# A change to a kernel

A Trainium2 kernel in raw Bass. Each change is traced through the code before it is run; then its result is given, and at the end why.

## The inputs

From the reference program:

~~~python
kernel_name = 'mk_hybrid_d1_jaxref_r8_0b7c15'
~~~

The reference program's inputs, by name, type and shape:

~~~text
L0_attn_a_hidden_states: float32 [8, 512, 128]
L0_attn_a_Wq: float32 [128, 1024]
L0_attn_a_Wk: float32 [128, 1024]
L0_attn_a_Wv: float32 [128, 1024]
L0_attn_a_Wo: float32 [1024, 128]
L0_attn_a_rel_bias_table: float32 [32, 16]
L0_attn_b_Wq: float32 [128, 128]
L0_attn_b_bq: float32 [128]
L0_attn_b_Wk: float32 [128, 128]
L0_attn_b_bk: float32 [128]
L0_attn_b_Wv: float32 [128, 128]
L0_attn_b_bv: float32 [128]
L0_attn_b_dist_emb: float32 [255, 8]
L0_attn_b_Wo: float32 [128, 128]
L0_attn_b_bo: float32 [128]
L0_attn_b_ln_gamma: float32 [128]
L0_attn_b_ln_beta: float32 [128]
L0_ffn_wqkv: float32 [2, 128, 1536]
L0_ffn_q_scale: float32 [2, 64]
L0_ffn_k_scale: float32 [2, 64]
L0_ffn_wo: float32 [2, 512, 128]
L0_ffn_ln_g: float32 [2, 128]
L0_ffn_ln_b: float32 [2, 128]
L0_ffn_w1: float32 [2, 128, 682]
L0_ffn_b1: float32 [2, 682]
L0_ffn_w2: float32 [2, 341, 128]
L0_ffn_b2: float32 [2, 128]
~~~

## The kernel

This version passes the check below. Parts that the changes do not touch are left out, as marked.

~~~python
from contextlib import ExitStack
import numpy as np
import concourse.bass as bass
from concourse import mybir
ALU = mybir.AluOpType
ACT = mybir.ActivationFunctionType
AX = mybir.AxisListType
F32 = mybir.dt.float32
I32 = mybir.dt.int32
P = 128
BATCH, SEQ, DIM = 8, 512, 128
LT = SEQ // P
NT = BATCH * LT
# ... lines 14 to 17 left out
BUCKETS = 32
TABLE_W = SEQ + (LT - 1) * P
DIST_W = 2 * SEQ
HF, DF = 8, 64
INNER = HF * DF
PAIRS_F = HF // 2
WINDOW = 64
KEYS = P + WINDOW
HID = 341
CHUNKS = [(0, 128), (128, 128), (256, HID - 256)]
# ... lines 28 to 30 left out
LN_EPS = 1e-5
L2_EPS = 1e-24
HB, DB = 16, 8
DIST_B = 255
SPLIT_ORDER = ([0, 0, 1, 1, 0, 2], [0, 1, 0, 1, 2, 0])
# ... lines 36 to 46 left out
def program(nc, arg):
    stack = ExitStack()
    phase = ExitStack()
    def sem(name):
        return stack.enter_context(nc.semaphore(name))
# ... lines 52 to 57 left out
    def starting(name, n):
        s = sem(name)
        START[s] = n
        return s
# ... lines 62 to 65 left out
    ident = keep("ident", [P, P])
    ps = stack.enter_context(nc.psum_tensor("ps", [P, 8, 512], F32))
    x_loaded, out_stored = sem("x_loaded"), sem("out_stored")
    ident_ready, phase_done = sem("ident_ready"), sem("phase_done")
    residual_added, gate = sem("residual_added"), sem("gate")
# ... lines 71 to 80 left out
    RSQRT_STEPS = 10
# ... lines 82 to 86 left out
    def rsqrt(dve, out, v, t, step, at):
        nc.vector.tensor_scalar(out.bitcast(I32), v.bitcast(I32), -0.5, 1597463007.0,
                                ALU.mult, ALU.add).then_inc(step, 1)
        for k in range(3):
            dve.wait_ge(step, at + 1 + 3 * k)
            nc.vector.tensor_tensor(t[0], out, out, ALU.mult).then_inc(step, 1)
            dve.wait_ge(step, at + 2 + 3 * k)
            nc.vector.scalar_tensor_tensor(t[1], t[0], -0.5, v, ALU.mult, ALU.mult).then_inc(step, 1)
            dve.wait_ge(step, at + 3 + 3 * k)
            nc.vector.scalar_tensor_tensor(out, t[1], 1.5, out, ALU.add, ALU.mult).then_inc(step, 1)
        dve.wait_ge(step, at + RSQRT_STEPS)
    def vector_ln(dve, k, kt=None, src=None, eps=LN_EPS):
        src = xs if src is None else src
        with dve.Fori(0, BATCH // 2) as bb:
            for q in range(2):
# ... lines 102 to 113 left out
                at = i * (RSQRT_STEPS + 1)
# ... lines 115 to 145 left out
    def sb(name, shape, dt=F32):
        return phase.enter_context(nc.sbuf_tensor(name, shape, dt))
# ... lines 148 to 226 left out
    def tensor_attn_a(pe):
# ... lines 228 to 261 left out
        def mix_values(u, par, lt):
# ... lines 263 to 273 left out
        def row_scales(u, par, busy):
# ... lines 275 to 327 left out
    def scalar_attn_a(act):
# ... lines 329 to 349 left out
        def step(s, par, first, last):
            if not last:
                move_q(s + 1, 1 - par)
            for a in range(8):
# ... lines 354 to 359 left out
                if a % 2 == 1:
                    out, src, place, use = moved_probs(s, a)
                    place.wait_full(act, use)
                    nc.scalar.activation(out, src, ACT.Copy).then_inc(place.emptied, 1)
# ... lines 364 to 370 left out
    def vector_attn_a(dve):
# ... lines 372 to 374 left out
        def bias_and_min(u, par, a):
# ... lines 376 to 381 left out
            dve.sem_inc(gate, 1)
            z = TABLE_W - SEQ - lt * P
            nc.vector.tensor_tensor_reduce(out=a_s[:, r, :], in0=ps[:, h, :], in1=a_table[:, par, h, z:z + SEQ],
                                           scale=1.0, scalar=BIG, op0=ALU.add, op1=ALU.min,
# ... lines 386 to 389 left out
        def move_out(u, par):
# ... lines 391 to 393 left out
            nc.vector.tensor_tensor(a_oT[:, :], ps[:, 4 + par, :], a_scale[:, :], ALU.mult).then_inc(a_oT_moved, 1)
        def add_to_x(u):
            dve.wait_ge(a_out_full, u + 1)
            dve.wait_ge(a_x_added, u + 1)
            rows = xs[:, bass.ts(u // PAIRS_A, LT), :].rearrange("p t d -> p (t d)")
            nc.vector.tensor_tensor(rows, rows, ps[:, QV_BANK, :], ALU.add).then_inc(a_x_added, 1)
        def step(s, par, first, last):
            if not last:
                move_k(s + 1, 1 - par)
            for a in range(8):
                if a < 7:
                    bias_and_min(s, par, a + 1)
                elif not last:
                    bias_and_min(s + 1, 1 - par, 0)
                if a % 2 == 0:
                    out, src, place, use = moved_probs(s, a)
                    place.wait_full(dve, use)
                    nc.vector.tensor_copy(out, src).then_inc(place.emptied, 1)
# ... lines 412 to 427 left out
    f_wqkv = sb("f_wqkv", [P, 3 * INNER])
    f_wo = sb("f_wo", [P, PAIRS_F, DIM])
    f_w1 = sb("f_w1", [P, 2 * HID])
    f_w2 = sb("f_w2", [P, 3, DIM])
    f_ln = sb("f_ln", [P, 2])
    f_b1 = sb("f_b1", [P, 2, 3])
    f_b2 = sb("f_b2", [P, DIM])
    f_gain = sb("f_gain", [P, 2, DF])
    f_angle = sb("f_angle", [P, 2, LT, 2, DF])
    f_cs = sb("f_cs", [P, 2, LT, 2, DF])
    f_mask = sb("f_mask", [P, 2, KEYS])
# ... lines 439 to 447 stand in the diff
    f_qk = sb("f_qk", [P, 2 * INNER])
    f_qT = sb("f_qT", [P, 2, PAIRS_F, P])
    f_kT = sb("f_kT", [P, PAIRS_F, WINDOW + SEQ])
    f_v = sb("f_v", [P, 2, INNER])
    f_vb = sb("f_vb", [P, 2, INNER])
    f_s = sb("f_s", [P, 2, 2, KEYS])
    f_min = sb("f_min", [P, 2, 2])
    f_p = sb("f_p", [P, 2, 2, KEYS])
    f_sum = sb("f_sum", [P, 2, HF])
    f_rsum = sb("f_rsum", [P, 2, HF])
    f_pT = sb("f_pT", [P, 2, 4, P])
    f_scale = sb("f_scale", [P, SEQ])
    f_oT = sb("f_oT", [P, SEQ])
# ... lines 461 to 469 stand in the diff
    f_hid = sb("f_hid", [P, 3, P])
# ... lines 471 to 515 stand in the diff
            before(l, layer)
            ffn_layer(eng, layer, step)
            if after is not None:
                after(layer)
            barrier(eng, layer + F_BARRIER[call])
    def sync_ffn_const(sp):
        sp.dma_start(f_angle[:, 0, :, :, :], arg["rotary"][0]).then_inc(f_const_loaded, 16)
        sp.dma_start(f_angle[:, 1, :, :, :], arg["rotary"][1]).then_inc(f_const_loaded, 16)
        sp.dma_start(f_mask[:, :, :], arg["window_mask"]).then_inc(f_const_loaded, 16)
    def sync_ffn(sp, call):
# ... lines 526 to 532 stand in the diff
            sp.dma_start(f_wo[:, :, :], arg["L0_ffn_wo"][l].rearrange("(c p) n -> p c n", p=P)).then_inc(done, 16)
            sp.dma_start(f_w1[:, :], arg["L0_ffn_w1"][l]).then_inc(done, 16)
            for c, (at, w) in enumerate(CHUNKS):
                sp.dma_start(f_w2[0:w, c, :], arg["L0_ffn_w2"][l, at:at + w, :]).then_inc(done, 16)
                for half in range(2):
                    sp.dma_start(f_b1[0:w, half, c:c + 1],
                                 arg["L0_ffn_b1"][l, half * HID + at:half * HID + at + w].unsqueeze(1)).then_inc(done, 16)
            sp.dma_start(f_ln[:, 0:1], arg["L0_ffn_ln_g"][l].unsqueeze(1)).then_inc(done, 16)
            sp.dma_start(f_ln[:, 1:2], arg["L0_ffn_ln_b"][l].unsqueeze(1)).then_inc(done, 16)
            sp.dma_start(f_b2[:, :], arg["L0_ffn_b2"][l].unsqueeze(0).broadcast_to([P, DIM])).then_inc(done, 16)
# ... lines 543 to 549 stand in the diff
            hold(sp, f_pv, a.g * 4 + 4)
            sp.dma_start(f_vb[0:WINDOW, 1 - a.par, :], f_v[WINDOW:P, a.par, :]).then_inc(f_vb_loaded[1 - a.par], 16)
        def after(layer):
            for q in range(2):
                hold(sp, f_vb_loaded[q], (layer + 1) * (8 * NT) + 16)
# ... lines 555 to 563 stand in the diff
            for h in range(2):
                swap = slice((1 - h) * 32, (1 - h) * 32 + 32)
                nc.gpsimd.tensor_tensor(f_cs[:, 0, :, :, h * 32:h * 32 + 32], f_angle[:, 0, :, :, h * 32:h * 32 + 32],
                                        f_gain[:, :, h * 32:h * 32 + 32].unsqueeze(1).broadcast_to([P, LT, 2, 32]),
                                        ALU.mult).then_inc(f_tabled, 1)
# ... lines 569 to 583 stand in the diff
                nc.gpsimd.tensor_tensor(f_rot[:, :], f_rc[:, :], f_rs[:, :], ALU.add).then_inc(f_rotated, 1)
                pool.wait_ge(f_rotated, a.g + 2)
                pool.wait_ge(f_rn_ready, a.g + 1)
# ... lines 587 to 606 stand in the diff
            r = i % 2
            pe.wait_ge(f_exped, b.g * 8 + 2 * i + 6)
            pe.wait_ge(f_pT_moved, b.g * 4 + i + 1)
            for h in range(2):
                nc.tensor.transpose(ps[:, 4, h * P:(h + 1) * P], f_p[:, r, h, WINDOW:KEYS], ident[:, :])
                last = nc.tensor.transpose(ps[0:WINDOW, 4, (2 + h) * P:(3 + h) * P], f_p[:, r, h, 0:WINDOW], ident[:, :])
            last.then_inc(f_pT_full, 1)
        def mix_values(b, i):
            if i == 0:
                pe.wait_ge(f_v_moved, b.g + 1)
                pe.wait_ge(f_vb_loaded[b.par], b.g * 8 + (16 if b.par == 0 else 24))
                pe.wait_ge(f_oT_moved, b.g + 1)
            pe.wait_ge(f_pT_moved, b.g * 4 + i + 2)
            for n, vals in enumerate((f_v, f_vb)):
                for h in range(2):
                    c = (2 * i + h) * DF
# ... lines 623 to 718 stand in the diff
                act.wait_ge(f_inverted, b.g + 1)
            act.wait_ge(f_pT_full, b.g * 4 + i + 1)
            for h in range(2):
# ... lines 722 to 747 stand in the diff
                if a.par == 0:
                    act.wait_ge(f_vb_loaded[1], a.g * 8 + 16)
                else:
                    act.wait_ge(f_vb_loaded[0], a.g * 8 + 8)
                copy(f_v[:, a.par, :], ps[:, V, :], f_v_moved)
            if b is not None:
                exps(b, 1)
                move_probs(b, 1)
# ... lines 756 to 788 stand in the diff
            dve.wait_ge(f_scored, b.g * 4 + i + 1)
# ... lines 790 to 796 stand in the diff
        def move_probs(b, i):
            dve.wait_ge(f_pT_full, b.g * 4 + i + 3)
# ... lines 799 to 864 stand in the diff
                nc.vector.tensor_copy(f_kT[:, :, WINDOW + a.lt * P:WINDOW + (a.lt + 1) * P],
                                      ps[:, 1, :].rearrange("p (i l) -> p i l", l=P)).then_inc(f_kT_moved, 1)
# ... lines 867 to 879 stand in the diff
    UNITS_B = BATCH * HB // QB
    STACK = 6 * DB
    WIN = SEQ + P
    EW = 2 * SEQ
    BF16 = mybir.dt.bfloat16
    split_dram = nc.dram_tensor("split_qk", [BATCH, 2, 3, P, SEQ], BF16).ap()
    stack_dram = nc.dram_tensor("stack_qk", [UNITS_B, 2, STACK, QB, SEQ], BF16).ap()
    rel_dram = [nc.dram_tensor("rel_q", [BATCH, LT, HB, P, WIN], F32).ap(),
                nc.dram_tensor("rel_k", [BATCH, LT, HB, P, WIN], F32).ap()]
    b_v_all = sb("b_v_all", [P, NT, DIM])
    b_wo = sb("b_wo", [P, HB // QB, DIM])
# ... lines 891 to 900 left out
    b_w = sbs("b_w", [P, 3, DIM])
    b_col = sbs("b_col", [P, 2])
    b_colq = sbs("b_colq", [P, 1])
    b_bv = sbs("b_bv", [P, DIM])
    b_bo = sbs("b_bo", [P, DIM])
# ... lines 906 to 916 left out
    def sync_b_prep(sp):
        done = b_const_loaded
        sp.wait_ge(b_pads, 2)
        for n in range(2):
            for c in range(2):
                sp.dma_start(b_onehot[:, n, c, :], arg["emb_onehot"][n, c * P:(c + 1) * P, :]).then_inc(done, 16)
        for g in range(6):
            sp.dma_start(b_emb[:, 0, g, :], arg["L0_attn_b_dist_emb"][0:P, :]).then_inc(done, 16)
            sp.dma_start(b_emb[0:DIST_B - P, 1, g, :], arg["L0_attn_b_dist_emb"][P:DIST_B, :]).then_inc(done, 16)
        sp.dma_start(b_pick[:, :, :], arg["stack_pick"]).then_inc(done, 16)
        for n, w in enumerate(("L0_attn_b_Wq", "L0_attn_b_Wk", "L0_attn_b_Wv")):
            sp.dma_start(b_w[:, n, :], arg[w]).then_inc(done, 16)
        for n, w in enumerate(("L0_attn_b_bq", "L0_attn_b_bk")):
            sp.dma_start(b_col[:, n:n + 1], arg[w].unsqueeze(1)).then_inc(done, 16)
        sp.dma_start(b_bv[:, :], arg["L0_attn_b_bv"].unsqueeze(0).broadcast_to([P, DIM])).then_inc(done, 16)
        sp.dma_start(b_bo[:, :], arg["L0_attn_b_bo"].unsqueeze(0).broadcast_to([P, DIM])).then_inc(done, 16)
        for h in range(QB):
            sp.dma_start(b_wo[32 * h:32 * h + DB, :, :],
                         arg["L0_attn_b_Wo"].rearrange("(q h c) n -> h c q n", h=QB, c=DB)[h]).then_inc(done, 16)
# ... lines 936 to 939 left out
    def tensor_b_prep(pe):
        pe.wait_ge(b_const_loaded, 16 * B_CONST)
        for n in range(2):
            for half in range(2):
                for c in range(2):
                    last = nc.tensor.matmul(ps[0:STACK, 2 * n + half, :], b_emb[:, c, :, :].rearrange("p g c -> p (g c)"),
                                            b_onehot[:, n, c, half * 512:(half + 1) * 512], start=(c == 0), stop=(c == 1))
            last.then_inc(b_e_full, 1)
    def vector_b_prep(dve):
# ... lines 949 to 956 left out
        for n in range(2):
# ... lines 958 to 965 left out
            for k in (1, 2):
                out = b_e[:, n, :] if k == 2 else b_e32[:, 1, :]
                src = b_e32[:, 0, :] if k == 1 else b_e32[:, 1, :]
# ... lines 969 to 973 left out
    def sync_b0(sp):
        def step(b, q, i):
            hold(sp, b_v_moved, b + 1)
            sp.dma_start(b_in[:, q, :], b_yT[:, bass.ts(b, SEQ)]).then_inc(b_in_loaded[q], 16)
            hold(sp, b_split, b * 3 + 9)
            for n in range(2):
                sp.dma_start(split_dram[b, n].rearrange("s p t -> p s t"),
                             b_spl[:, q, :, n * SEQ:(n + 1) * SEQ]).then_inc(b_split_stored[q], 16)
# ... lines 982 to 986 left out
        def step(b, q, i):
            pe.wait_ge(b_in_loaded[q], i * 16 + 16)
            pe.wait_ge(b_qk_moved, b * 2 + 2)
            pe.wait_ge(b_v_moved, b + 1)
            for n in range(2):
                nc.tensor.matmul(ps[:, 4 * q + n, :], b_w[:, n, :], b_in[:, q, :], start=True, stop=True)
            for rt in range(LT):
                last = nc.tensor.matmul(ps[:, 4 * q + 2, rt * P:(rt + 1) * P], b_in[:, q, rt * P:(rt + 1) * P],
                                        b_w[:, 2, :], start=True, stop=True)
            last.then_inc(b_proj_full, 1)
        b0_loop(pe, step)
    def scalar_b0(act):
        act.wait_ge(b_const_loaded, 16 * B_CONST)
        act.wait_ge(b_e_step, 1)
        def step(b, q, i):
# ... lines 1002 to 1005 left out
            nc.scalar.activation(b_qk32[:, q, SEQ:2 * SEQ], ps[:, 4 * q + 1, :], ACT.Identity,
                                 bias=b_col[:, 1:2]).then_inc(b_qk_moved, 1)
# ... lines 1008 to 1014 left out
    def pool_b0(pool):
        def step(b, q, i):
            for k in range(2):
                pool.wait_ge(b_split, b * 3 + 7 + k)
                src = b_qk32[:, q, :] if k == 0 else b_res[:, q, 0, :]
                nc.gpsimd.tensor_tensor(b_res[:, q, k, :], src, b_spl[:, q, k, :], ALU.subtract).then_inc(b_resid, 1)
        b0_loop(pool, step)
    def vector_b0(dve):
        def step(b, q, i):
            dve.wait_ge(b_proj_full, b + 1)
            nc.vector.tensor_tensor(b_v_all[:, bass.ts(b, LT), :], ps[:, 4 * q + 2, :].rearrange("p (t d) -> p t d", t=LT),
                                    b_bv[:, :].unsqueeze(1).broadcast_to([P, LT, DIM]), ALU.add).then_inc(b_v_moved, 1)
# ... lines 1027 to 1042 left out
    def sync_b1_loads(pool):
        def step(u, q, i):
            hold(pool, b_st_stored[q], i * 32 + 32)
            hold(pool, b_rel_full[0], u * 16 + 16)
            hold(pool, b_rel_full[1], u * 16 + 16)
            for n in range(2):
                for g in range(6):
                    at = (n * 3 + SPLIT_ORDER[n][g]) * (P * SEQ)
                    src = bass.AP(split_dram.tensor, (u // QB) * (6 * P * SEQ) + (u % QB) * (QB * DB * SEQ) + at,
                                  [[SEQ, DB], [DB * SEQ, QB], [1, SEQ]])
                    pool.dma_start(b_st[n][DB * g:DB * g + DB, q, :, :], src).then_inc(b_st_loaded[q], 16)
        unit_loop(pool, step)
    def sync_b1(sp):
        def step(u, q, i):
            hold(sp, b_st_loaded[q], i * 192 + 192)
            for n in range(2):
                sp.dma_start(stack_dram[u, n], b_st[n][:, q, :, :]).then_inc(b_st_stored[q], 16)
            for lt in range(LT):
                for n in range(2):
                    hold(sp, b_rel_moved[n], u * 16 + (lt * QB + QB + 2))
                    dst = bass.AP(rel_dram[n].tensor,
                                  (u // QB) * (LT * HB * P * WIN) + (u % QB) * (QB * P * WIN) + lt * (HB * P * WIN),
                                  [[WIN, P], [P * WIN, QB], [1, WIN]])
                    sp.dma_start(dst, b_stage[n][:, lt % 2, :, :]).then_inc(b_rel_stored[n][lt % 2], 16)
# ... lines 1067 to 1071 left out
    def tensor_b1(pe):
        def step(u, q, i):
            pe.wait_ge(b_st_loaded[q], i * 192 + 192)
            for lt in range(LT):
                at = EW - WIN - lt * P
                for h in range(QB):
                    for n in range(2):
                        bank = 4 * n + 2 * (h % 2)
# ... lines 1080 to 1085 left out
    def moves_b1(eng, n, move):
        def step(u, q, i):
            for lt in range(LT):
                eng.wait_ge(b_rel_stored[n][lt % 2], u * 32 + (16 * (lt // 2) + 16))
                for h in range(QB):
                    bank = 4 * n + 2 * (h % 2)
                    eng.wait_ge(b_rel_full[n], u * 16 + (lt * QB + h + 33))
                    move(b_stage[n][:, lt % 2, h, :], ps[:, bank:bank + 2, :].rearrange("p b n -> p (b n)")[:, 0:WIN])\
                        .then_inc(b_rel_moved[n], 1)
# ... lines 1095 to 1128 left out
    def pool_b2(pool):
        nc.gpsimd.memset(c_v[:, :, :, :, :], 0.0).then_inc(c_pad, 1)
        pool.wait_ge(c_pad, 1)
        def step(u, q, i):
# ... lines 1133 to 1135 left out
            for rt in range(LT):
                src = bass.AP(rel_dram[1].tensor, (u // QB) * (LT * HB * P * WIN) + (u % QB) * (QB * P * WIN)
# ... lines 1138 to 1145 left out
    def sync_b2(sp):
        def step(u, q, i):
            for lt in range(LT):
                hold(sp, c_biased, u * TILES + (QB * lt + 4))
                src = bass.AP(rel_dram[0].tensor, (u // QB) * (LT * HB * P * WIN) + (u % QB) * (QB * P * WIN)
                              + (lt * HB * P * WIN + P - 1), [[WIN - 1, P], [P * WIN, QB], [1, SEQ]])
                sp.dma_start(c_rq[:, lt % 2, :, :], src).then_inc(c_rq_loaded[lt % 2], 16)
        unit_loop(sp, step)
    def tensor_b2(pe):
# ... lines 1155 to 1172 left out
        def mix_values(u, q, lt):
# ... lines 1174 to 1183 left out
        def row_scales(u, q):
            pe.wait_ge(c_inverted, u + 1)
            pe.wait_ge(c_scale_moved, u + 1)
            for lt in range(LT):
                for h in range(QB):
                    a = lt * QB + h
                    last = nc.tensor.matmul(ps[32 * h:32 * h + 32, 6, lt * P:(lt + 1) * P],
                                            c_rsum[:, q, a:a + 1].broadcast_to([P, 32]), ident[:, :],
                                            start=True, stop=True)
            last.then_inc(c_scale_full, 1)
# ... lines 1194 to 1225 left out
    def scalar_b2(act):
# ... lines 1227 to 1236 left out
        def step(s, q, first, last):
            for a in range(TILES):
# ... lines 1239 to 1242 left out
                if a % 2 == 1:
                    out, src = moved_probs_b(a)
# ... lines 1245 to 1251 left out
    def vector_b2(dve):
# ... lines 1253 to 1275 left out
        def step(s, q, first, last):
            for a in range(TILES):
# ... lines 1278 to 1281 left out
                if a % 2 == 0:
                    out, src = moved_probs_b(a)
# ... lines 1284 to 1305 left out
        def step(b, q, i):
            gain, shift = (d_gain[:, n, :].unsqueeze(1).broadcast_to([P, LT, DIM]) for n in range(2))
            rows = y[:, bass.ts(b, LT), :]
            hold(pool, ln_rows_done, b * LT + (3 * BATCH * LT + 3 * LT))
            nc.gpsimd.tensor_tensor(rows, ln_rows[:, q, :, :], gain, ALU.mult).then_inc(ln_copied, 1)
            hold(pool, ln_copied, b + (3 * BATCH + 3))
            nc.gpsimd.tensor_tensor(rows, rows, shift, ALU.add).then_inc(d_shifted, 1)
        b0_loop(pool, step)
    def vector_b3(dve):
        vector_ln(dve, 3, src=y, eps=B_EPS)
# ... lines 1316 to 1447 left out
    half, exact = BUCKETS // 2, BUCKETS // 4
# ... lines 1449 to 1455 left out
    half = np.arange(0, DF, 2, dtype=f)
# ... lines 1457 to 1500 left out
~~~

## The check

Each version is built for the chip and then run in the instruction-level simulator with its race detector on. The run must end, and the outputs must be finite and agree with the reference within bounds. A version can fail by a data race, a semaphore race, a deadlock, NaN or inf, wrong values, a read of memory that it has not written, or a refusal by the build. The simulator fills memory that was never written with NaN and refuses most reads of bytes that still belong to an earlier tile.

## Change 1, to the kernel above

~~~diff
--- before.py
+++ after.py
@@ -439,9 +439,9 @@
     f_x = sb("f_x", [P, LT, DIM])
     f_hT = sb("f_hT", [P, SEQ + 1])
     f_sq = sb("f_sq", [P, 2 * INNER])
-    f_ss = sb("f_ss", [P, 2, 16])
-    f_rn = sb("f_rn", [P, 16])
-    f_t = sb("f_t", [P, 2, 16])
+    f_ss = sb("f_ss", [P, 2, 17])
+    f_rn = sb("f_rn", [P, 17])
+    f_t = sb("f_t", [P, 2, 17])
     f_rc = sb("f_rc", [P, 2 * INNER])
     f_rs = sb("f_rs", [P, 2 * INNER])
     f_rot = sb("f_rot", [P, 2 * INNER])
@@ -461,9 +461,6 @@
     f_h2T = sb("f_h2T", [P, SEQ + 1])
     f_st = sb("f_st", [P, 6])
     f_mv = sb("f_mv", [P, 2])
-    f_var = sb("f_var", [P, 1])
-    f_rstd = sb("f_rstd", [P, 1])
-    f_t2 = sb("f_t2", [P, 2])
     f_hn = sb("f_hn", [P, DIM])
     f_hnT = sb("f_hnT", [P, DIM])
     f_gelu = sb("f_gelu", [P, 3, P])
@@ -471,45 +468,50 @@
     f_xb = sb("f_xb", [P, 2, DIM])
     f_const_loaded, f_w_loaded, f_zeros, f_tabled = sem("f_const_loaded"), sem("f_w_loaded"), sem("f_zeros"), sem("f_tabled")
     F_LOADS = 17
+    F_ZEROS = 7
     f_x_read = sem("f_x_read")
-    f_xT_full, f_xT_moved = sem("f_xT_full"), sem("f_xT_moved")
+    f_xT_full, f_xT_moved = sem("f_xT_full"), starting("f_xT_moved", 2)
     f_qk_full, f_squared, f_turned = sem("f_qk_full"), sem("f_squared"), starting("f_turned", 3)
-    f_norm_step, f_rn_ready = starting("f_norm_step", RSQRT_STEPS + 2), sem("f_rn_ready")
+    f_ss_step, f_rsqrt_step, f_rn_ready = starting("f_ss_step", 2), sem("f_rsqrt_step"), sem("f_rn_ready")
     f_rotated, f_normed = starting("f_rotated", 1), starting("f_normed", 1)
     f_v_full, f_v_moved, f_vb_loaded = sem("f_v_full"), sem("f_v_moved"), [starting("f_vb_loaded0", 16), starting("f_vb_loaded1", 16)]
     f_qkT_full, f_qT_moved, f_kT_moved = starting("f_qkT_full", 1), starting("f_qT_moved", 2), starting("f_kT_moved", 1)
     f_scored, f_masked, f_exped = sem("f_scored"), starting("f_masked", 2), starting("f_exped", 4)
     f_pT_full, f_pT_moved, f_pv = starting("f_pT_full", 2), starting("f_pT_moved", 1), starting("f_pv", 4)
-    f_inverted, f_scale_full, f_scale_moved = starting("f_inverted", 2), sem("f_scale_full"), sem("f_scale_moved")
+    f_inverted, f_scale_full, f_scale_moved = starting("f_inverted", 2), starting("f_scale_full", 2), sem("f_scale_moved")
     f_oT_moved, f_out_full, f_x_mid = starting("f_oT_moved", 1), sem("f_out_full"), sem("f_x_mid")
-    f_x2T_full, f_x2T_moved, f_h2_full = sem("f_x2T_full"), sem("f_x2T_moved"), sem("f_h2_full")
+    f_x2T_full, f_x2T_moved, f_h2_full = sem("f_x2T_full"), starting("f_x2T_moved", 2), sem("f_h2_full")
     f_ln_step, f_hn_ready = sem("f_ln_step"), starting("f_hn_ready", 1)
-    f_hnT_full, f_hnT_moved = starting("f_hnT_full", 1), sem("f_hnT_moved")
+    f_hnT_full, f_hnT_moved = starting("f_hnT_full", 1), starting("f_hnT_moved", 1)
     f_gate_full, f_value_full, f_gelued, f_hid_ready = (sem("f_gate_full"), sem("f_value_full"), starting("f_gelued", 3),
                                                         starting("f_hid_ready", 3))
     f_ff_full, f_xb_ready, f_y_stored = starting("f_ff_full", 1), sem("f_xb_ready"), starting("f_y_stored", 4)
-    LN_STEPS_F = RSQRT_STEPS + 3
-    NORM_STEPS = RSQRT_STEPS + 2
-    XT, V, HN, VALUE, SCALE = 6, 6, 6, 6, 6
-    X2T, H2, GATE, FF, OUT = 7, 7, 7, 7, 7
+    SCORES, SCALE, V, VALUE, GATE = 2, 3, 3, 3, 7
+    xT, x2T, h2, hnT = (ps[:, 6, n * P:(n + 1) * P] for n in range(4))
+    result = ps[:, 7, 3 * P:4 * P]
     class Tile:
         def __init__(self, t, layer, lt):
-            self.t, self.g, self.lt, self.par = t, t + layer * NT, lt, lt % 2
+            self.t, self.g, self.lt, self.par, self.layer = t, t + layer * NT, lt, lt % 2, layer
+        def next(self):
+            return Tile(self.t + 1, self.layer, (self.lt + 1) % LT)
+        def is_last(self):
+            return isinstance(self.t, int) and self.t == NT - 1
+    LAGS = {"a": 0, "b": 1, "d": 2, "c": 3}
+    F_PIPE = NT + 3
     def ffn_layer(eng, layer, step):
-        def run(s, m, **kind):
-            a = Tile(s, layer, m % LT) if kind.get("a", True) else None
-            b = Tile(s - 1, layer, (m - 1) % LT) if kind.get("b", True) else None
-            c = Tile(s - 2, layer, (m - 2) % LT) if kind.get("c", True) else None
-            step(a, b, c)
-        run(0, 0, b=False, c=False)
-        run(1, 1, c=False)
+        def run(s, m, kinds="abdc"):
+            step(s + layer * F_PIPE, *(Tile(s - LAGS[k], layer, (m - LAGS[k]) % LT) if k in kinds else None
+                                       for k in "abdc"))
+        run(0, 0, "a")
+        run(1, 1, "ab")
+        run(2, 2, "abd")
         with eng.Fori(0, (NT - 4) // 4) as i:
             for q in range(4):
-                run(i * 4 + 2 + q, 2 + q)
-        run(NT - 2, NT - 2)
+                run(i * 4 + 3 + q, 3 + q)
         run(NT - 1, NT - 1)
-        run(NT, NT, a=False)
-        run(NT + 1, NT + 1, a=False, b=False)
+        run(NT, NT, "bdc")
+        run(NT + 1, NT + 1, "dc")
+        run(NT + 2, NT + 2, "c")
     def ffn_layers(eng, call, step, before, after=None):
         with eng.Fori(0, DEPTH) as l:
             layer = l + call * DEPTH
@@ -526,7 +528,7 @@
         n_const = 48 * (call + 1)
         sync_ffn_const(sp)
         sp.wait_ge(f_const_loaded, n_const)
-        sp.wait_ge(f_zeros, 6 * (call + 1))
+        sp.wait_ge(f_zeros, F_ZEROS * (call + 1))
         def before(l, layer):
             done = f_w_loaded
             sp.dma_start(f_wqkv[:, :], arg["L0_ffn_wqkv"][l]).then_inc(done, 16)
@@ -543,7 +545,7 @@
             for n, name in enumerate(("L0_ffn_q_scale", "L0_ffn_k_scale")):
                 row = arg[name][l].unsqueeze(0)
                 sp.dma_start(f_gain[:, n, :], row.broadcast_to([P, DF])).then_inc(done, 16)
-        def step(a, b, c):
+        def step(n, a, b, d, c):
             if a is None:
                 return
             hold(sp, f_v_moved, a.g + 1)
@@ -555,9 +557,9 @@
         ffn_layers(sp, call, step, before, after)
     def pool_ffn(pool, call):
         for n, buf in enumerate((f_hT[DIM // 2:P, 0:1], f_h2T[DIM // 2:P, 0:1], f_qT[:, :, :, :], f_kT[:, :, 0:WINDOW],
-                                 f_vb[:, :, :], f_pT[:, :, :, :])):
-            nc.gpsimd.memset(buf, 0.0).then_inc(f_zeros, 1)
-            pool.wait_ge(f_zeros, 6 * call + n + 1)
+                                 f_vb[:, :, :], f_pT[:, :, :, :], f_ss[:, 1, :])):
+            nc.gpsimd.memset(buf, 1.0 if n == 6 else 0.0).then_inc(f_zeros, 1)
+            pool.wait_ge(f_zeros, F_ZEROS * call + n + 1)
         def before(l, layer):
             pool.wait_ge(f_w_loaded, (layer + 1) * (16 * F_LOADS))
             pool.wait_ge(f_const_loaded, 48 * (call + 1))
@@ -569,15 +571,20 @@
                 nc.gpsimd.tensor_tensor(f_cs[:, 1, :, :, h * 32:h * 32 + 32], f_angle[:, 1, :, :, h * 32:h * 32 + 32],
                                         f_gain[:, :, swap].unsqueeze(1).broadcast_to([P, LT, 2, 32]),
                                         ALU.mult).then_inc(f_tabled, 1)
-        def step(a, b, c):
-            if a is not None:
-                pool.wait_ge(f_y_stored, a.g + 1)
-                pool.sem_inc(gate, 1)
-                nc.gpsimd.tensor_copy(f_x[:, a.lt, :], y[:, a.t, :]).then_inc(f_x_read, 1)
+            load_x(Tile(0, layer, 0))
+        def load_x(a):
+            nc.gpsimd.tensor_copy(f_x[:, a.lt, :], y[:, a.t, :]).then_inc(f_x_read, 1)
+        def step(n, a, b, d, c):
             if c is not None:
                 pool.wait_ge(f_x_mid, c.g + 1)
                 pool.wait_ge(f_y_stored, c.g + 3)
                 nc.gpsimd.tensor_tensor(f_xb[:, c.par, :], f_x[:, c.lt, :], f_b2[:, :], ALU.add).then_inc(f_xb_ready, 1)
+            if a is not None and not a.is_last():
+                if c is not None:
+                    pool.wait_ge(f_x2T_full, c.g + 1)
+                    pool.wait_ge(f_xb_ready, c.g + 1)
+                    pool.sem_inc(gate, 1)
+                load_x(a.next())
             if a is not None:
                 pool.wait_ge(f_turned, a.g * 3 + 6)
                 pool.wait_ge(f_normed, a.g + 1)
@@ -587,20 +594,21 @@
                 pool.wait_ge(f_qkT_full, a.g + 1)
                 nc.gpsimd.tensor_tensor(f_qk[:, :].rearrange("p (h d) -> p h d", d=DF),
                                         f_rot[:, :].rearrange("p (h d) -> p h d", d=DF),
-                                        f_rn[:, :].unsqueeze(2).broadcast_to([P, 16, DF]), ALU.mult).then_inc(f_normed, 1)
+                                        f_rn[:, 0:16].unsqueeze(2).broadcast_to([P, 16, DF]),
+                                        ALU.mult).then_inc(f_normed, 1)
         ffn_layers(pool, call, step, before)
     def tensor_ffn(pe, call):
         mm = nc.tensor.matmul
         def before(l, layer):
             pe.wait_ge(f_w_loaded, (layer + 1) * (16 * F_LOADS))
-            pe.wait_ge(f_zeros, 6 * (call + 1))
+            pe.wait_ge(f_zeros, F_ZEROS * (call + 1))
         def scores(b, i):
             if i == 0:
                 pe.wait_ge(f_qT_moved, b.g * 2 + 4)
                 pe.wait_ge(f_kT_moved, b.g + 2)
             pe.wait_ge(f_masked, b.g * 8 + 2 * i + 2)
             for h in range(2):
-                last = mm(ps[:, 2 + h, 0:KEYS], f_qT[:, h, i, :], f_kT[:, i, b.lt * P:b.lt * P + KEYS],
+                last = mm(ps[:, SCORES, h * KEYS:(h + 1) * KEYS], f_qT[:, h, i, :], f_kT[:, i, b.lt * P:b.lt * P + KEYS],
                           start=True, stop=True)
             last.then_inc(f_scored, 1)
         def transpose_probs(b, i):
@@ -623,96 +631,119 @@
                     last = mm(ps[64 * h:64 * h + 64, 5, i * P:(i + 1) * P], vals[:, b.par, c:c + DF],
                               f_pT[:, i % 2, 2 * n + h, :], start=(n == 0), stop=(n == 1))
             last.then_inc(f_pv, 1)
-        def step(a, b, c):
+        def row_scales(a, d, c):
+            pe.wait_ge(f_inverted, d.g + 3)
+            if c is not None:
+                pe.wait_ge(f_hid_ready, c.g * 3 + 3)
+            else:
+                pe.wait_ge(f_v_moved, a.g)
+            for i in range(HF):
+                last = mm(ps[64 * (i % 2):64 * (i % 2) + 64, SCALE, (i // 2) * P:(i // 2 + 1) * P],
+                          f_rsum[:, d.par, i:i + 1].broadcast_to([P, DF]), ident[:, :], start=True, stop=True)
+            last.then_inc(f_scale_full, 1)
+        def join_heads(d, c):
+            pe.wait_ge(f_oT_moved, d.g + 2)
+            if c is not None:
+                pe.wait_ge(f_y_stored, c.g + 4)
+            for i in range(PAIRS_F):
+                last = mm(result, f_oT[:, i * P:(i + 1) * P], f_wo[:, i, :], start=(i == 0), stop=(i == PAIRS_F - 1))
+            last.then_inc(f_out_full, 1)
+        def mlp_up(a, d, c):
+            pe.wait_ge(f_hnT_moved, c.g + 2)
+            if d is not None:
+                pe.wait_ge(f_x_mid, d.g + 1)
+            else:
+                pe.wait_ge(f_y_stored, c.g + 4)
+            if a is not None:
+                pe.wait_ge(f_v_moved, a.g + 1)
+            elif d is not None:
+                pe.wait_ge(f_scale_moved, d.g + 1)
+            else:
+                pe.wait_ge(f_hid_ready, c.g * 3 + 3)
+            for half, full in ((1, f_gate_full), (0, f_value_full)):
+                for n, (at, w) in enumerate(CHUNKS):
+                    last = mm(ps[0:w, GATE if half else VALUE, n * P:(n + 1) * P],
+                              f_w1[:, half * HID + at:half * HID + at + w], f_hnT[:, :], start=True, stop=True)
+                last.then_inc(full, 1)
+        def mlp_down(c):
+            pe.wait_ge(f_hid_ready, c.g * 3 + 6)
+            for n, (at, w) in enumerate(CHUNKS):
+                last = mm(result, f_hid[0:w, n, :], f_w2[0:w, n, :], start=(n == 0), stop=(n == 2))
+            last.then_inc(f_ff_full, 1)
+        def step(n, a, b, d, c):
             if a is not None:
                 pe.wait_ge(f_x_read, a.g + 1)
-                if b is not None:
-                    pe.wait_ge(f_v_moved, a.g)
-                    if c is not None:
-                        pe.wait_ge(f_scale_moved, a.g - 1)
-                nc.tensor.transpose(ps[:, XT, 0:P], f_x[:, a.lt, :], ident[:, :]).then_inc(f_xT_full, 1)
+                if c is not None:
+                    pe.wait_ge(f_hnT_moved, c.g + 1)
+                elif b is not None:
+                    pe.wait_ge(f_xT_moved, a.g * 2 + 2)
+                nc.tensor.transpose(xT, f_x[:, a.lt, :], ident[:, :]).then_inc(f_xT_full, 1)
+            if d is not None:
+                row_scales(a, d, c)
+            if c is not None:
+                pe.wait_ge(f_x_mid, c.g + 1)
+                if a is not None:
+                    pe.wait_ge(f_xT_moved, a.g * 2 + 4)
+                else:
+                    pe.wait_ge(f_hnT_moved, c.g + 1)
+                nc.tensor.transpose(x2T, f_x[:, c.lt, :], ident[:, :]).then_inc(f_x2T_full, 1)
             if b is not None:
                 scores(b, 0)
-            if c is not None:
-                pe.wait_ge(f_x_mid, c.g + 1)
-                nc.tensor.transpose(ps[:, X2T, 0:P], f_x[:, c.lt, :], ident[:, :]).then_inc(f_x2T_full, 1)
             if a is not None:
-                pe.wait_ge(f_xT_moved, a.g * 2 + 2)
+                pe.wait_ge(f_xT_moved, a.g * 2 + 4)
                 pe.wait_ge(f_qT_moved, a.g * 2 + 2)
                 pe.wait_ge(f_kT_moved, a.g + 1)
                 h = f_hT[:, a.lt * P:(a.lt + 1) * P]
                 mm(ps[:, 0, :], h, f_wqkv[:, 0:INNER], start=True, stop=True)
                 mm(ps[:, 1, :], h, f_wqkv[:, INNER:2 * INNER], start=True, stop=True).then_inc(f_qk_full, 1)
+            if c is not None:
+                pe.wait_ge(f_x2T_moved, c.g * 2 + 4)
+                nc.tensor.transpose(h2, f_h2T[:, c.lt * P:(c.lt + 1) * P], ident[:, :]).then_inc(f_h2_full, 1)
+            if a is not None:
+                if d is not None:
+                    pe.wait_ge(f_scale_moved, d.g + 1)
+                elif b is not None:
+                    pe.wait_ge(f_v_moved, a.g)
                 mm(ps[:, V, :], h, f_wqkv[:, 2 * INNER:3 * INNER], start=True, stop=True).then_inc(f_v_full, 1)
             if b is not None:
                 transpose_probs(b, 0)
                 scores(b, 1)
-            if c is not None:
-                pe.wait_ge(f_x2T_moved, c.g * 2 + 2)
-                nc.tensor.transpose(ps[:, H2, 0:P], f_h2T[:, c.lt * P:(c.lt + 1) * P], ident[:, :]).then_inc(f_h2_full, 1)
+            if d is not None:
+                join_heads(d, c)
             if b is not None:
+                mix_values(b, 0)
                 transpose_probs(b, 1)
                 scores(b, 2)
-                mix_values(b, 0)
             if c is not None:
                 pe.wait_ge(f_hn_ready, c.g + 2)
-                if a is not None:
-                    pe.wait_ge(f_v_moved, a.g + 1)
-                else:
-                    pe.wait_ge(f_scale_moved, c.g + 1)
-                nc.tensor.transpose(ps[:, HN, 0:P], f_hn[:, :], ident[:, :]).then_inc(f_hnT_full, 1)
+                nc.tensor.transpose(hnT, f_hn[:, :], ident[:, :]).then_inc(f_hnT_full, 1)
             if b is not None:
                 transpose_probs(b, 2)
                 scores(b, 3)
                 mix_values(b, 1)
             if c is not None:
-                pe.wait_ge(f_hnT_moved, c.g + 1)
-                for half, full in ((1, f_gate_full), (0, f_value_full)):
-                    for n, (at, w) in enumerate(CHUNKS):
-                        last = mm(ps[0:w, GATE if half else VALUE, n * P:(n + 1) * P],
-                                  f_w1[:, half * HID + at:half * HID + at + w], f_hnT[:, :], start=True, stop=True)
-                    last.then_inc(full, 1)
+                mlp_up(a, d, c)
+            if a is not None:
+                pe.wait_ge(f_normed, a.g + 2)
+                for k in range(2):
+                    for i in range(PAIRS_F):
+                        last = nc.tensor.transpose(ps[:, k, i * P:(i + 1) * P],
+                                                   f_qk[:, k * INNER + i * P:k * INNER + (i + 1) * P], ident[:, :])
+                last.then_inc(f_qkT_full, 1)
             if b is not None:
                 transpose_probs(b, 3)
-            if a is not None:
-                pe.wait_ge(f_normed, a.g + 2)
-                for n in range(2):
-                    for i in range(PAIRS_F):
-                        last = nc.tensor.transpose(ps[:, n, i * P:(i + 1) * P],
-                                                   f_qk[:, n * INNER + i * P:n * INNER + (i + 1) * P], ident[:, :])
-                last.then_inc(f_qkT_full, 1)
-            if b is not None:
                 mix_values(b, 2)
             if c is not None:
-                pe.wait_ge(f_hid_ready, c.g * 3 + 6)
-                for n, (at, w) in enumerate(CHUNKS):
-                    last = mm(ps[:, FF, 0:DIM], f_hid[0:w, n, :], f_w2[0:w, n, :], start=(n == 0), stop=(n == 2))
-                last.then_inc(f_ff_full, 1)
+                mlp_down(c)
             if b is not None:
                 mix_values(b, 3)
-                pe.wait_ge(f_inverted, b.g + 3)
-                if c is not None:
-                    pe.wait_ge(f_hid_ready, c.g * 3 + 6)
-                elif a is not None:
-                    pe.wait_ge(f_v_moved, a.g + 1)
-                for i in range(HF):
-                    last = mm(ps[64 * (i % 2):64 * (i % 2) + 64, SCALE, (i // 2) * P:(i // 2 + 1) * P],
-                              f_rsum[:, b.par, i:i + 1].broadcast_to([P, DF]), ident[:, :], start=True, stop=True)
-                last.then_inc(f_scale_full, 1)
-                pe.wait_ge(f_oT_moved, b.g + 2)
-                if c is not None:
-                    pe.wait_ge(f_y_stored, c.g + 5)
-                for i in range(PAIRS_F):
-                    last = mm(ps[:, OUT, 0:DIM], f_oT[:, i * P:(i + 1) * P], f_wo[:, i, :],
-                              start=(i == 0), stop=(i == PAIRS_F - 1))
-                last.then_inc(f_out_full, 1)
         ffn_layers(pe, call, step, before)
     def scalar_ffn(act, call):
         def copy(out, src, done):
             nc.scalar.activation(out, src, ACT.Copy).then_inc(done, 1)
         def before(l, layer):
             act.wait_ge(f_w_loaded, (layer + 1) * (16 * F_LOADS))
-            act.wait_ge(f_zeros, 6 * (call + 1))
+            act.wait_ge(f_zeros, F_ZEROS * (call + 1))
         def exps(b, i):
             r = i % 2
             if i == 0:
@@ -722,26 +753,30 @@
                 act.wait_ge(f_masked, b.g * 8 + 2 * i + h + 3)
                 nc.scalar.activation(f_p[:, r, h, :], f_s[:, r, h, :], ACT.Exp, bias=f_min[:, r, h:h + 1], scale=-1.0,
                                      accum_out=f_sum[:, b.par, 2 * i + h:2 * i + h + 1]).then_inc(f_exped, 1)
-        def shifted(buf, bank, tile, done):
+        def shifted(buf, src, tile, done):
             at, half = tile.lt * P, DIM // 2
-            copy(buf[0:half, at:at + P], ps[0:half, bank, 0:P], done)
-            copy(buf[half:P, at + 1:at + P + 1], ps[half:P, bank, 0:P], done)
+            copy(buf[0:half, at:at + P], src[0:half, :], done)
+            copy(buf[half:P, at + 1:at + P + 1], src[half:P, :], done)
         def move_probs(b, i):
             act.wait_ge(f_pT_full, b.g * 4 + i + 3)
             nc.scalar.activation(f_pT[:, i % 2, 0:2, :].rearrange("p h l -> p (h l)"), ps[:, 4, 0:2 * P], ACT.Copy)
             copy(f_pT[0:WINDOW, i % 2, 2:4, :].rearrange("p h l -> p (h l)"), ps[0:WINDOW, 4, 2 * P:4 * P], f_pT_moved)
-        def step(a, b, c):
+        def step(n, a, b, d, c):
             if a is not None:
                 act.wait_ge(f_xT_full, a.g + 1)
-                shifted(f_hT, XT, a, f_xT_moved)
+                shifted(f_hT, xT, a, f_xT_moved)
+            if c is not None:
+                act.wait_ge(f_x2T_full, c.g + 1)
+                shifted(f_h2T, x2T, c, f_x2T_moved)
+            if d is not None:
+                act.wait_ge(f_scale_full, d.g + 3)
+                act.wait_ge(f_oT_moved, d.g + 1)
+                copy(f_scale[:, :], ps[:, SCALE, :], f_scale_moved)
             if b is not None:
                 exps(b, 0)
-            if c is not None:
-                act.wait_ge(f_x2T_full, c.g + 1)
-                shifted(f_h2T, X2T, c, f_x2T_moved)
             if a is not None:
                 act.wait_ge(f_qk_full, a.g + 1)
-                act.wait_ge(f_norm_step, a.g * NORM_STEPS + 1)
+                act.wait_ge(f_ss_step, a.g * 2 + 1)
                 nc.scalar.activation(f_sq[:, :], ps[:, 0:2, :].rearrange("p b n -> p (b n)"),
                                      ACT.Square).then_inc(f_squared, 1)
                 act.wait_ge(f_v_full, a.g + 1)
@@ -756,33 +791,29 @@
                 exps(b, 2)
             if c is not None:
                 act.wait_ge(f_hnT_full, c.g + 2)
-                nc.scalar.activation(f_hnT[:, :], ps[:, HN, 0:P], ACT.Identity, bias=f_ln[:, 1:2],
+                nc.scalar.activation(f_hnT[:, :], hnT, ACT.Identity, bias=f_ln[:, 1:2],
                                      scale=f_ln[:, 0:1]).then_inc(f_hnT_moved, 1)
             if b is not None:
                 exps(b, 3)
             if c is not None:
                 act.wait_ge(f_gate_full, c.g + 1)
                 act.wait_ge(f_hid_ready, c.g * 3 + 3)
-                for n, (at, w) in enumerate(CHUNKS):
-                    nc.scalar.activation(f_gelu[0:w, n, :], ps[0:w, GATE, n * P:(n + 1) * P], ACT.Gelu,
-                                         bias=f_b1[0:w, 1, n:n + 1]).then_inc(f_gelued, 1)
-            if b is not None:
-                move_probs(b, 3)
+                for k, (at, w) in enumerate(CHUNKS):
+                    nc.scalar.activation(f_gelu[0:w, k, :], ps[0:w, GATE, k * P:(k + 1) * P], ACT.Gelu,
+                                         bias=f_b1[0:w, 1, k:k + 1]).then_inc(f_gelued, 1)
             if a is not None:
                 act.wait_ge(f_qkT_full, a.g + 2)
                 for h in range(2):
                     rows = slice(64 * h, 64 * h + 64)
                     copy(f_qT[rows, h, :, :].rearrange("p i l -> p (i l)"), ps[rows, 0, :], f_qT_moved)
             if b is not None:
-                act.wait_ge(f_scale_full, b.g + 1)
-                act.wait_ge(f_oT_moved, b.g + 1)
-                copy(f_scale[:, :], ps[:, SCALE, :], f_scale_moved)
+                move_probs(b, 3)
         ffn_layers(act, call, step, before)
     def vector_ffn(dve, call):
         tt, ts, stt = nc.vector.tensor_tensor, nc.vector.tensor_scalar, nc.vector.scalar_tensor_tensor
         def before(l, layer):
             dve.wait_ge(f_w_loaded, (layer + 1) * (16 * F_LOADS))
-            dve.wait_ge(f_zeros, 6 * (call + 1))
+            dve.wait_ge(f_zeros, F_ZEROS * (call + 1))
             dve.wait_ge(f_tabled, (layer + 1) * 4)
         def mask_and_min(b, i):
             r = i % 2
@@ -790,7 +821,7 @@
             dve.wait_ge(f_exped, b.g * 8 + 2 * i + 2)
             dve.sem_inc(gate, 1)
             for h in range(2):
-                nc.vector.tensor_tensor_reduce(out=f_s[:, r, h, :], in0=ps[:, 2 + h, 0:KEYS],
+                nc.vector.tensor_tensor_reduce(out=f_s[:, r, h, :], in0=ps[:, SCORES, h * KEYS:(h + 1) * KEYS],
                                                in1=f_mask[:, 1 if b.lt == 0 else 0, :], scale=1.0, scalar=BIG,
                                                op0=ALU.add, op1=ALU.min, accum_out=f_min[:, r, h:h + 1]
                                                ).then_inc(f_masked, 1)
@@ -799,66 +830,86 @@
             nc.vector.tensor_copy(f_pT[:, i % 2, 0:2, :].rearrange("p h l -> p (h l)"), ps[:, 4, 0:2 * P])
             nc.vector.tensor_copy(f_pT[0:WINDOW, i % 2, 2:4, :].rearrange("p h l -> p (h l)"),
                                   ps[0:WINDOW, 4, 2 * P:4 * P]).then_inc(f_pT_moved, 1)
-        def turn(a):
+        qk = ps[:, 0:2, :].rearrange("p b (h d) -> p b h d", d=DF)
+        def turn_cos(a):
             dve.wait_ge(f_squared, a.g + 1)
             dve.wait_ge(f_rotated, a.g + 1)
-            qk = ps[:, 0:2, :].rearrange("p b (h d) -> p b h d", d=DF)
-            out_c = f_rc[:, :].rearrange("p (b h d) -> p b h d", b=2, d=DF)
-            out_s = f_rs[:, :].rearrange("p (b h d) -> p b h d", b=2, d=DF)
-            tt(out_c, qk, f_cs[:, 0, a.lt, :, :].unsqueeze(2).broadcast_to([P, 2, HF, DF]), ALU.mult).then_inc(f_turned, 1)
+            tt(f_rc[:, :].rearrange("p (b h d) -> p b h d", b=2, d=DF), qk,
+               f_cs[:, 0, a.lt, :, :].unsqueeze(2).broadcast_to([P, 2, HF, DF]), ALU.mult).then_inc(f_turned, 1)
+        def turn_sin(a):
+            out = f_rs[:, :].rearrange("p (b h d) -> p b h d", b=2, d=DF)
             for h in range(2):
                 to, src = slice(h * 32, h * 32 + 32), slice((1 - h) * 32, (1 - h) * 32 + 32)
-                tt(out_s[:, :, :, to], qk[:, :, :, src],
+                tt(out[:, :, :, to], qk[:, :, :, src],
                    f_cs[:, 1, a.lt, :, to].unsqueeze(2).broadcast_to([P, 2, HF, 32]), ALU.mult).then_inc(f_turned, 1)
-        def inverse_norms(a):
-            at = (a.g + 1) * NORM_STEPS
-            nc.vector.tensor_reduce(f_ss[:, 0, :], f_sq[:, :].rearrange("p (h d) -> p h d", d=DF), AX.X,
-                                    ALU.add).then_inc(f_norm_step, 1)
-            dve.wait_ge(f_norm_step, at + 1)
-            dve.wait_ge(f_normed, a.g + 1)
-            ts(f_ss[:, 1, :], f_ss[:, 0, :], L2_EPS, None, ALU.max).then_inc(f_norm_step, 1)
-            dve.wait_ge(f_norm_step, at + 2)
-            rsqrt(dve, f_rn[:, :], f_ss[:, 1, :], [f_t[:, 0, :], f_t[:, 1, :]], f_norm_step, at + 2)
-            dve.sem_inc(f_rn_ready, 1)
-        def layer_norm(c):
-            at = c.g * LN_STEPS_F
-            src = ps[:, H2, 0:P]
+        def sum_squares(a):
+            nc.vector.tensor_reduce(f_ss[:, 0, 0:16], f_sq[:, :].rearrange("p (h d) -> p h d", d=DF), AX.X,
+                                    ALU.add).then_inc(f_ss_step, 1)
+        def clamp_squares(a):
+            dve.wait_ge(f_ss_step, a.g * 2 + 3)
+            ts(f_ss[:, 1, 0:16], f_ss[:, 0, 0:16], L2_EPS, None, ALU.max).then_inc(f_ss_step, 1)
+        def statistics(c):
+            at = c.g * 3
             dve.wait_ge(f_h2_full, c.g + 1)
-            nc.vector.bn_stats(f_st[:, :], src).then_inc(f_ln_step, 1)
+            nc.vector.bn_stats(f_st[:, :], h2).then_inc(f_ln_step, 1)
             dve.wait_ge(f_ln_step, at + 1)
             dve.wait_ge(f_hn_ready, c.g + 1)
             dve.sem_inc(gate, 1)
             nc.vector.bn_aggr(f_mv[:, :], f_st[:, :]).then_inc(f_ln_step, 1)
             dve.wait_ge(f_ln_step, at + 2)
-            ts(f_var[:, :], f_mv[:, 1:2], LN_EPS, None, ALU.add).then_inc(f_ln_step, 1)
-            dve.wait_ge(f_ln_step, at + 3)
-            rsqrt(dve, f_rstd[:, :], f_var[:, :], [f_t2[:, 0:1], f_t2[:, 1:2]], f_ln_step, at + 3)
-            dve.wait_ge(f_hnT_full, c.g + 1)
-            ts(f_hn[:, :], src, f_mv[:, 0:1], f_rstd[:, 0:1], ALU.subtract, ALU.mult).then_inc(f_hn_ready, 1)
-        def step(a, b, c):
+            ts(f_ss[:, 1, 16:17], f_mv[:, 1:2], LN_EPS, None, ALU.add).then_inc(f_ln_step, 1)
+        def inverse_roots(n, a, c):
+            if a is not None:
+                dve.wait_ge(f_ss_step, a.g * 2 + 4)
+                dve.wait_ge(f_normed, a.g + 1)
+            if c is not None:
+                dve.wait_ge(f_ln_step, c.g * 3 + 3)
+                if a is None:
+                    dve.wait_ge(f_normed, c.layer * NT + (NT + 1))
+            rsqrt(dve, f_rn[:, :], f_ss[:, 1, :], [f_t[:, 0, :], f_t[:, 1, :]], f_rsqrt_step, n * RSQRT_STEPS)
+            if a is not None:
+                dve.sem_inc(f_rn_ready, 1)
+        def step(n, a, b, d, c):
+            if d is not None:
+                dve.wait_ge(f_scale_moved, d.g + 1)
+                dve.wait_ge(f_pv, d.g * 4 + 8)
+                tt(f_oT[:, :], ps[:, 5, :], f_scale[:, :], ALU.mult).then_inc(f_oT_moved, 1)
             if b is not None:
                 mask_and_min(b, 0)
+            if c is not None:
+                statistics(c)
             if a is not None:
-                turn(a)
+                turn_cos(a)
             if b is not None:
                 move_probs(b, 0)
                 mask_and_min(b, 1)
             if a is not None:
-                inverse_norms(a)
-            if c is not None:
-                layer_norm(c)
+                turn_sin(a)
+                sum_squares(a)
+            if d is not None:
+                dve.wait_ge(f_out_full, d.g + 1)
+                tt(f_x[:, d.lt, :], f_x[:, d.lt, :], result, ALU.add).then_inc(f_x_mid, 1)
+            if a is not None:
+                clamp_squares(a)
             if b is not None:
                 mask_and_min(b, 2)
+            if a is not None or c is not None:
+                inverse_roots(n, a, c)
+            if c is not None:
+                dve.wait_ge(f_hnT_full, c.g + 1)
+                ts(f_hn[:, :], h2, f_mv[:, 0:1], f_rn[:, 16:17], ALU.subtract, ALU.mult).then_inc(f_hn_ready, 1)
+            if b is not None:
                 mask_and_min(b, 3)
                 move_probs(b, 2)
                 dve.wait_ge(f_exped, b.g * 8 + 12)
+                dve.wait_ge(f_scale_full, b.g + 1)
                 nc.vector.reciprocal(f_rsum[:, b.par, :], f_sum[:, b.par, :]).then_inc(f_inverted, 1)
             if c is not None:
                 dve.wait_ge(f_value_full, c.g + 1)
                 dve.wait_ge(f_ff_full, c.g + 1)
-                for n, (at, w) in enumerate(CHUNKS):
-                    dve.wait_ge(f_gelued, c.g * 3 + n + 4)
-                    stt(f_hid[0:w, n, :], ps[0:w, VALUE, n * P:(n + 1) * P], f_b1[0:w, 0, n:n + 1], f_gelu[0:w, n, :],
+                for k, (at, w) in enumerate(CHUNKS):
+                    dve.wait_ge(f_gelued, c.g * 3 + k + 4)
+                    stt(f_hid[0:w, k, :], ps[0:w, VALUE, k * P:(k + 1) * P], f_b1[0:w, 0, k:k + 1], f_gelu[0:w, k, :],
                         ALU.add, ALU.mult).then_inc(f_hid_ready, 1)
             if a is not None:
                 dve.wait_ge(f_qkT_full, a.g + 2)
@@ -867,13 +918,7 @@
             if c is not None:
                 dve.wait_ge(f_ff_full, c.g + 2)
                 dve.wait_ge(f_xb_ready, c.g + 1)
-                tt(y[:, c.t, :], ps[:, FF, 0:DIM], f_xb[:, c.par, :], ALU.add).then_inc(f_y_stored, 1)
-            if b is not None:
-                dve.wait_ge(f_scale_moved, b.g + 1)
-                dve.wait_ge(f_pv, b.g * 4 + 8)
-                tt(f_oT[:, :], ps[:, 5, :], f_scale[:, :], ALU.mult).then_inc(f_oT_moved, 1)
-                dve.wait_ge(f_out_full, b.g + 1)
-                tt(f_x[:, b.lt, :], f_x[:, b.lt, :], ps[:, OUT, 0:DIM], ALU.add).then_inc(f_x_mid, 1)
+                tt(y[:, c.t, :], result, f_xb[:, c.par, :], ALU.add).then_inc(f_y_stored, 1)
         ffn_layers(dve, call, step, before)
     phase.close()
     QB = 4
~~~

### Trace

1. Hunks in order.
- `f_ss`, `f_rn` and `f_t` grow from 16 to 17 columns. `f_var`, `f_rstd` and `f_t2` go.
- New starting values for `f_xT_moved`, `f_x2T_moved`, `f_scale_full` (2) and `f_hnT_moved` (1). `f_norm_step` becomes `f_ss_step` and `f_rsqrt_step`.
- PSUM: SCORES in bank 2; SCALE, V, VALUE in bank 3; xT, x2T, h2, hnT as quarters of bank 6; GATE (columns 0-383) and `result` (384-511) in bank 7.
- The pipe gets stage d: a, b, d, c lag by 0, 1, 2, 3; `F_PIPE` = 35.
- Pool: a seventh memset (`f_ss[:, 1, :]` to 1.0), and `load_x` runs one tile ahead.
- PE, ACT and DVE: steps reordered; one `rsqrt` serves the norms and the layer norm.

2. Loop cover. With NT = 32 the static runs are s = 0, 1, 2, the Fori gives 7 x 4 trips (s = 3..30), then 31..34. At s = 3+q, m = 3+q, so `lt` is right modulo 4. c is s-3: first 0 at s = 3, last 31 at s = 34. `is_last` is true only for the static run 31, and no Fori trip reaches t = 31.

3. `f_rsqrt_step`. Each call makes 1 + 9 = 10 increments. It runs when a or c exists: a for s = 0..31, c for 32..34, so 35 times a layer. n*10 with n = s + layer*35 matches.

4. Is column 16 written before the first `rsqrt`? At s = 0 no layer-norm variance exists. The memset writes all 17 columns, and DVE waits `f_zeros` at 7*(call+1). At s >= 32 columns 0-15 keep old finite sums. `f_ss_step` starts at 2 and gains 2 a tile: Square waits a*2+1 (reduce of a-1), clamp a*2+3, rsqrt a*2+4. `f_ln_step` gains 3 a tile, and the wait is c*3+3. All agree.

5. Can `rsqrt` overwrite `f_rn` while Pool reads it? `f_normed` starts at 1, and a.g+1 means that a-1 is done. With a absent, layer*32+33 covers the whole layer. DVE's own read of column 16 is closed by `dve.wait_ge(f_hn_ready, c.g + 1)` in the next `statistics`.

6. Bank 6 has four tenants, and the Trainium skill's PSUM page makes any two engines in one bank and quadrant at once a collision. A middle step:
- xT waits `f_hnT_moved` c.g+1, which with start 1 means hnT of c-1 is copied.
- x2T waits `f_xT_moved` a*2+4, both copies of a.
- h2 waits `f_x2T_moved` c*2+4.
- hnT waits `f_hn_ready` c+2, so bn_stats and the hn read are over.

At s = 3 the hnT wait asks nothing of this layer, yet PE already waited for both xT copies of tile 2 before its QK product in s = 2. At s = 1 and 2, xT waits `a.g * 2 + 2`. At s >= 32, x2T waits hnT of c-1. No overlap remains here.

7. Bank 3. `row_scales` waits `f_hid_ready` c*3+3, VALUE of c-1 read. V waits `f_scale_moved` d+1. VALUE waits `f_v_moved` a+1, else scale of d, else hid of c-1. At s = 2, c is None and `pe.wait_ge(f_v_moved, a.g)` covers V of tile 1. Each tenant waits for the previous reader.

8. Bank 7. `join_heads` waits `f_y_stored` c+4, y of c-1, which implies its gelu reads. GATE waits `f_x_mid` d+1, so DVE has read `result`; at s = 34 it waits y of c-1. `mlp_down` waits hid of c, which follows all three gelus. Do the start flags of GATE clear a running sum? No: PE issues GATE between the complete join group and the complete down group.

9. Bank 2: both heads occupy 0-383, and `scores` waits `f_masked` b*8+2i+2, all earlier masks, so the DVE read is finished. Banks 0 and 1: Square precedes `turn_cos`; the transposes wait `f_normed` a+2, after Pool saw all three turns. ACT then reads bank 0 and DVE bank 1. Bank 5: `mix_values(b, 0)` waits `f_oT_moved` b+1, the multiply for d.

10. `f_pT` slots: does a transposed tile land on values still being mixed? PE order is T0, mix0, T1, T2, mix1, T3, mix2, mix3. T2 follows mix0, T3 follows mix1, the next T0 follows mix2 and the next T1 follows mix3. The Trainium skill's TensorE page says matmuls start and complete in program order, so `f_pT_full` also shows that the old slot was read.

11. `load_x(a.next())` targets slot (lt+1)%4, which is c's slot. Its last readers are PE's x2T and Pool's own xb add. Pool waits `f_x2T_full` c+1 and `f_xb_ready` c+1, and x_mid of c is already awaited. x2T of c needs x_read of a, loaded one step earlier, so no cycle.

12. The next layer's first loads have c None. Pool ended the last layer having waited `f_y_stored` c+3 at c = 31, which means y through tile 29, so slots 0 and 1 and those y rows are ordered. Slots 2 and 3 (x2T of tiles 30, 31) rest on the layer barrier and on `pool.wait_ge(f_w_loaded, ...)`, weights fetched after SP's barrier. The barrier body is left out; weight reloading already needs it to cover PE's last reads. y rows 30 and 31 are read at s = 29 and 30, well after further y waits.

13. Deadlock, middle step. DVE oT(d) needs scale from ACT, which needs `row_scales` (inverted d, hid c-1: last step). ACT does xT, x2T, scale; PE reaches x2T after xT is moved. mask(b,0) → exps(b,0) → Square → turn_cos. T0 → move 0; S1 → mask 1 → exps 1 → T1, S2. Join follows oT; x_mid follows join. mask 2 precedes rsqrt and hn, and S2 precedes hnT. Then hnT → T2, S3 → mask 3. PE's up needs hnT_moved, which ACT makes after exps 2. rn_ready → Pool normed → qkT → qT. T3 needs exps 3 and DVE's move 2, both earlier. ACT's move 3 stands after qT, and PE's qkT stands before T3. down needs hid; mix3 needs move 3. No cycle. At s = 33 and 34 only d and c remain, and their chain is the same.

14. `f_sum` and `f_rsum`. Row scales for b now run in the next step. `f_rsum[b.par]` was read for b-2, and `dve.wait_ge(f_scale_full, b.g + 1)` with start 2 says exactly that. `f_scale` is rewritten after `f_oT_moved` d+1, the multiply of d-1.

15. `f_v` and `f_vb`: V of a overwrites tile d's slot; mix of d ended earlier on PE, and the copy waits for the DMA of a-2 (8a+16 even, 8a+8 odd). The counts fit start 16. In `f_hT` and `f_h2T` the four tiles of a batch write disjoint columns of each partition, column 0 of partitions 64 to 127 being the zero pad.

16. Semaphores with two producers: `f_pT_moved` alternates DVE and ACT, but each T(i+1) waits for move i, so values are met in order. Operands are legal: Pool touches only SBUF, and each DVE operation has one PSUM tensor input.

17. Weighing: no fault found. The riskiest access is PE's writing of bank 6 beside ACT and DVE readers, closed by `pe.wait_ge(f_xT_moved, a.g * 2 + 4)` and `pe.wait_ge(f_hn_ready, c.g + 2)`. Doubt stays on the unseen barrier and on left-out names. The forecast is a pass.

Verdict before the run: it passes the check (chance of passing: 83 in 100).

### Result

The version passed the check.

## Why change 1 passed

A near version failed with a data race:

~~~text
PsumBankConflict: PSUM bank conflict (core 0): Activation READ(ps) and the earlier DVE READ(ps) both use PSUM bank 0, partitions 0-31, and nothing orders them: the earlier instruction is DVE instruction #1905 and engine Activation is only synchronized with DVE instructions through #1904.
Prior Instruction I-10965 : DVE TensorTensor wait:S[f_rotated]>=R[DVE_tmp_10961] out=[dt.float32@f_rc_set:[[1024, 128], [1, 1024]]] in=[dt.float32@ps_set:[[4096, 128], [1, 1024]], dt.float32@f_cs_set:[[1024, 128], [64, 2], [0, 8], [1, 64]]] op=AluOpType.mult  update:S[f_turned]++1
[cut]
~~~

From that version to this one (the hunks that bear on the fault; 7 others are left out):

~~~diff
--- before.py
+++ after.py
@@ -830,5 +833,5 @@
         qk = ps[:, 0:2, :].rearrange("p b (h d) -> p b h d", d=DF)
         def turn_cos(a):
-            dve.wait_ge(f_qk_full, a.g + 1)
+            dve.wait_ge(f_squared, a.g + 1)
             dve.wait_ge(f_rotated, a.g + 1)
             tt(f_rc[:, :].rearrange("p (b h d) -> p b h d", b=2, d=DF), qk,
@@ -841,5 +844,4 @@
                    f_cs[:, 1, a.lt, :, to].unsqueeze(2).broadcast_to([P, 2, HF, 32]), ALU.mult).then_inc(f_turned, 1)
         def sum_squares(a):
-            dve.wait_ge(f_squared, a.g + 1)
             nc.vector.tensor_reduce(f_ss[:, 0, 0:16], f_sq[:, :].rearrange("p (h d) -> p h d", d=DF), AX.X,
                                     ALU.add).then_inc(f_ss_step, 1)
~~~

One place that can break is PSUM banks 0 and 1. Once `f_qk_full` rises, two engines want the same QK product: ACT's Square reads `ps[:, 0:2, :]` and DVE's `turn_cos` reads it through `qk`. Both only read, yet the message reports two reads as a bank conflict. The Trainium skill's PSUM page agrees: any two engines in one bank and quadrant at once collide, reads against reads included.

In this version `turn_cos` opens with `dve.wait_ge(f_squared, a.g + 1)`. `f_squared` starts at 0 and Square raises it once per tile, so the multiply starts only after that tile's Square is complete. `turn_sin` and `sum_squares` follow on DVE, so the latter needs no wait of its own.

The near version had `dve.wait_ge(f_qk_full, a.g + 1)` there and waited for `f_squared` only in `sum_squares`, after the turn. The message's DVE TensorTensor writes `f_rc`, reads `ps` and `f_cs`, and waits on `f_rotated`: it is `turn_cos`. The ACT instruction is cut from the message; it is likely Square.

The pass is the simulator's; the chip was not run.

The trace in hindsight. The forecast was right. Step 9 decided it with "Square precedes `turn_cos`", which is true, but it quoted no line; the closing wait is on `f_squared`. Step 17 ranked bank 6 as riskiest instead, while the near run broke in bank 0.

One step has false words. Step 13: "At s = 33 and 34 only d and c remain". At s = 33 d and c remain; at s = 34 only c does (`run(NT + 2, NT + 2, "c")`). No deadlock follows. Step 16 is inexact in "each DVE operation has one PSUM tensor input": it is at most one, since `sum_squares`, `clamp_squares` and `rsqrt` read SBUF alone; the operands are still legal.

Step 12 rested partly on the barrier, whose body is left out. The pass shows no fault met there in the simulator, and settles the same for the left-out names of step 17.

To carry over. When a reordering lets two engines read the same PSUM bank after one matmul, check that the second reader waits for the first reader's semaphore and not just for the matmul's, even though neither writes.
